# A change to a kernel

A Trainium2 kernel in raw Bass. Each change is traced through the code before it is run; then its result is given, and at the end why.

## The inputs

The reference program's inputs, by name, type and shape:

~~~text
L0_attn_x: float32 [2, 1024, 256]
L0_attn_norm_w: float32 [256]
L0_attn_norm_b: float32 [256]
L0_attn_x_proj_w: float32 [256, 256]
L0_attn_dt_proj_w: float32 [256, 128]
L0_attn_dt_proj_b: float32 [256]
L0_attn_A_log: float32 [256, 64]
L0_attn_D_param: float32 [256]
L0_attn_out_proj_w: float32 [256, 256]
L0_ffn_gate_w: float32 [64, 256]
L0_ffn_gate_bias: float32 [64]
L0_ffn_w_up_shared: float32 [256, 512]
L0_ffn_w_down_shared: float32 [512, 256]
L0_ffn_w1_experts: float32 [64, 256, 128]
L0_ffn_w2_experts: float32 [64, 128, 256]
~~~

## The kernel

This version passes the check below. Parts that the changes do not touch are left out, as marked.

~~~python
import numpy as np
import concourse.bass as bass
from concourse import mybir
from contextlib import ExitStack
P = 128
T = 2048
NBATCH = 2
L = T // NBATCH
D = 256
N = 64
RANK = 128
PERIOD = 64
EXPERTS, TOPK, GROUPS, TOPG = 64, 6, 8, 4
INTER, SHARED = 128, 512
SCALE = 2.5
EPS = 1e-5
BIG = 1e30
TT = T // P
BLK = 8
CH = D // BLK
PAIRS = CH // 2
SL = NBATCH * PAIRS
GRP = 8
PRE = 1
NPRE = PRE * SL
LATE = (BLK - 1) * SL + 7
COMB = 9
MBUF = 3
NPAIR = 80
SLOTS = SL // 2 * (BLK - 1 - PRE)
REST = 8
FIRST = 2
DEFER = 0
NMT = 2 * NPAIR
NXT = NMT
DLEAD, GLEAD, ULEAD = 2, 4, 3
SUB = 4
NPK = 4
NGS = 4
GSLEAD = 8
YPART = {1: (0, 6), 3: (6, 11), 5: (11, 16)}
assert LATE == (BLK - 1) * SL + GSLEAD - 1 and NMT >= (T * TOPK + EXPERTS * (P - 1)) // P
PARTS = 3
ROWS = PARTS * 2 * SUB
RING = 12
def state_space_and_experts(nc, x, xprojT, dtT, vecs, A_l, outT, gateT, gbias, w_up, w_down, w_exp, out):
    f32, bf16 = mybir.dt.float32, mybir.dt.bfloat16
    i32, u32 = mybir.dt.int32, mybir.dt.uint32
    ALU, ACT, AX = mybir.AluOpType, mybir.ActivationFunctionType, mybir.AxisListType
    ctx = ExitStack()
    with ctx:
        def sb(name, shape, dt=f32):
            return ctx.enter_context(nc.sbuf_tensor(name, shape, dt))
        def sem(name):
            return ctx.enter_context(nc.semaphore(name))
        pk_d = nc.dram_tensor("pk_d", (NBATCH * D // (2 * SUB), P, 512), bf16, kind="Internal").ap()
        xg_d = nc.dram_tensor("xg_d", (NXT * P, D), f32, kind="Internal").ap()
        xs_d = nc.dram_tensor("xs_d", (T, D), f32, kind="Internal").ap()
        yg_d = nc.dram_tensor("yg_d", (NMT * P, D), f32, kind="Internal").ap()
        g_d = nc.dram_tensor("g_d", (D, NBATCH, L), f32, kind="Internal").ap()
        ys_d = nc.dram_tensor("ys_d", (D, NBATCH, L), f32, kind="Internal").ap()
        map_d = nc.dram_tensor("map_d", (2 * P, 1), u32, kind="Internal").ap()
        X = sb("X", [P, TT, D])
        XN = sb("XN", [P, TT, D])
        xnT = sb("xnT", [P, 2, T])
        vec = sb("vec", [P, 2, 4])
        wn = sb("wn", [P, TT, TOPK])
        slot = sb("slot", [P, TOPK, TT], i32)
        emap = sb("emap", [1, 2 * P], u32)
        ident = sb("ident", [P, P])
# ... lines 71 to 73 left out
        CB = sb("CB", [P, NBATCH, PERIOD, 32])
        H = sb("H", [P, 2 * GRP, L])
        U = sb("U", [P, 4, L])
        GS = sb("GS", [P, 2, L])
        PK = sb("PK", [P, NPK, 512], bf16)
        sel = sb("sel", [P, SUB, P], bf16)
        YS = sb("YS", [P, 2, P])
        XG = sb("XG", [P, MBUF, 2, D])
        WE = sb("WE", [P, MBUF, 2, 2 * INTER + D])
        W1 = WE[:, :, :, 0:2 * INTER].rearrange("p a u (k i) -> p a u k i", k=2)
        W2 = WE[:, :, :, 2 * INTER:]
        XT = sb("XT", [P, 2, 2, P])
        RL = sb("RL", [P, 2, P])
        AS = sb("AS", [P, 2, P])
        YO = sb("YO", [P, MBUF, 2, D])
        ps = ctx.enter_context(nc.psum_tensor("ps", [P, 8, 512], f32))
# ... lines 90 to 101 left out
        prt = [flat(H[:, 9:10, :]), YO[:, 0:2, :, :].rearrange("p m u d -> p (m u d)").bitcast(bf16)
               .rearrange("p (a t) -> p a t", t=L)]
        gslot = [X[:, 4 * n:4 * n + 4, :].rearrange("p a d -> p (a d)") for n in range(NGS)]
        wup = WE[:, 0, :, :]
        wdn = WE[:, 1, :, :].rearrange("p u (k m) -> p (u k) m", k=2)
        hid = [WE[:, 2, 0, :], WE[:, 2, 1, :], XG[:, 0, :, :].rearrange("p u d -> p (u d)"),
               XG[:, 1, :, :].rearrange("p u d -> p (u d)")]
        shared_out = [RL[:, :, :].rearrange("p u t -> p (u t)"), AS[:, :, :].rearrange("p u t -> p (u t)"),
                      XG[:, 2, 0, :], XG[:, 2, 1, :]]
        wo = sb("wo", [P, 2, D])
        dwo = sb("dwo", [P, 2, D])
        yT = X[:, :, :].rearrange("p a d -> p (a d)").rearrange("p (h b t) -> p h b t", h=2, b=NBATCH)
        sc = U[:, 2, :]
        scb = U[:, 0, :]
        ra = U[:, 1, :]
        rb = H[:, 7, :]
        OH = [H[:, 8 + k // 2, k % 2 * 512:(k % 2 + 1) * 512].bitcast(bf16) for k in range(TOPK)]
        pos = H[:, 11, :]
        tot = H[:, 12, :]
# ... lines 121 to 142 left out
        x_again = sem("x_again")
# ... lines 144 to 149 left out
        consts = sem("consts")
# ... lines 151 to 186 left out
        slots_ready = sem("slots_ready")
# ... lines 188 to 205 left out
        moe_out = sem("moe_out")
        dwo_ready = sem("dwo_ready")
        y_turned = sem("y_turned")
        up_mm = sem("up_mm")
        up_relu = sem("up_relu")
        up_sq = sem("up_sq")
        fin_mm = sem("fin_mm")
        fin_free = sem("fin_free")
        comb = sem("comb")
        out_ready = sem("out_ready")
        s_acur = [sem(f"decay_rates_loaded{b}") for b in range(2)]
        s_pk = [sem(f"parts_loaded{n}") for n in range(NPK)]
        s_gs = [sem(f"g_rows_loaded{n}") for n in range(NGS)]
        g_stored = sem("g_stored")
        g_copied = sem("g_copied")
        ga_bcast = sem("ga_bcast")
        s_we = [sem(f"experts_loaded{b}") for b in range(MBUF)]
        sel_ready = sem("sel_ready")
        s_ys = [sem(f"y_stored{b}") for b in range(2)]
        s_mx = [sem(f"moe_loaded{b}") for b in range(MBUF)]
        s_mo = [sem(f"moe_stored{b}") for b in range(MBUF)]
        s_y = [sem(f"y_{k}_loaded") for k in ("first_half", "second_half", "last_block", "last_groups")]
        s_g = [sem(f"rows_gathered{b}") for b in range(RING)]
        s_os = [sem(f"out_stored{b}") for b in range(2)]
        def row(n):
            return WE[:, n % RING // 4, n % 4 // 2, n % 2 * D:(n % 2 + 1) * D]
        def at_least_0(value):
            return max(value, 0) if isinstance(value, int) else value
        def vector_tile(i):
            return i < NPRE or i >= LATE or i % 4 == 3
        def on_gpsimd(it, c):
            return not vector_tile(it * SL + c) if isinstance(it, int) else c % 4 != 3
        def by_gpsimd(it, c):
            if isinstance(it, int):
                return sum(not vector_tile(i) for i in range(it * SL + c))
            return (it - PRE) * (SL // 4 * 3) + c // 4 * 3 + min(c % 4, 3)
        def by_vector(it, c):
            if isinstance(it, int):
                return sum(vector_tile(i) for i in range(it * SL + c))
            return NPRE + (it - PRE) * (SL // 4) + c // 4
        def by_dma(it, c):
            if isinstance(it, int):
                return sum(not vector_tile(i) and i % 2 == 0 for i in range(it * SL + c))
            return (it - PRE) * (SL // 2) + (c + 1) // 2
        def by_act(it, c):
            if isinstance(it, int):
                return sum(not vector_tile(i) and i % 4 == 1 for i in range(it * SL + c))
            return (it - PRE) * (SL // 4) + (c + 2) // 4
        def dma_slot(c):
            return c // 2 % NGS
        def act_slot(c):
            return c // 4 % 2
        def g_rows_dma(it, c):
            return on_gpsimd(it, c) and c % 2 == 0
        def g_copy_act(it, c):
            return on_gpsimd(it, c) and c % 4 == 1
        def two_g(it, c):
            return isinstance(it, int) and (it * SL + c < NPRE or it * SL + c >= LATE)
        def half_g(it, c):
            return not two_g(it, c) and not on_gpsimd(it, c)
        def a_tile(c):
            return ps[:, 2 * (c % 2):2 * (c % 2) + 2, :].rearrange("p a c -> p (a c)")
        def copy_step(i, k):
            return {(NPRE + 1, 0): 28, (NPRE + 1, 1): 29, (NPRE + 5, 0): 30}.get((i, k), i - 8 + 2 * k)
        def copies(it, s):
            n = it * SL + s if isinstance(it, int) else 3 * SL + s
            return [(k, i - n + s) for i in range(n, n + 10) for k in range(2)
                    if NPRE <= i < LATE and i % 4 == 1 and copy_step(i, k) == n]
        def beyond(it, c):
            return isinstance(it, int) and it * SL + c >= BLK * SL
        PAIR_SLOT = [n for n in range(FIRST, SLOTS - 2) if (n - FIRST) % REST != REST - 1][:NPAIR]
        assert len(PAIR_SLOT) == NPAIR
        def pair_in(n):
            return PAIR_SLOT.index(n) if n in PAIR_SLOT else None
        def pairs_until(n):
            return sum(a <= n for a in PAIR_SLOT)
        block = ctx.enter_context(nc.Block())
        JOBS = ([(kind, 2 * g + h, who) for g in range(4) for kind, who in (("xn2T", "dve"), ("xnT", "act")) for h in range(2)]
                + [("dpre", q, "act") for q in range(3)] + [("dt", q, "dve") for q in range(2)]
                + [("dpre", 3, "act")] + [("dt", q, "dve") for q in range(2, 4)]
                + [("logit", q, "act") for q in range(2)] + [("B", q, "act") for q in range(4)]
                + [("C", q, "dve") for q in range(2)]
                + [("prefix", q, "act") for q in range(4)] + [("dt", q, "dve") for q in range(4, 8)])
        JN = {(k, q): n for n, (k, q, _) in enumerate(JOBS)}
        def bank_user(n):
            return n - 8 if n < 36 else n - 4
        def job_bank(n):
            return n % 8 if n < 36 else n - 36
        assert JN["prefix", 0] == 32 and JN["dt", 4] == 36 and [job_bank(JN["B", q]) for q in (2, 3)] == [4, 5]
        SH_FIRST, SH_LAST = 12, 26
        def shared_bank(step):
            return 4 + step % 2 if step < SH_LAST else 6
        def evac_no(n):
            return sum(1 for _, _, c in JOBS[:n + 1] if c == JOBS[n][2])
        @block.sync
        def _(sp):
# ... lines 302 to 316 left out
            def store_zeros(first, last):
                for c in range(first, last):
                    sp.dma_start(zr[:, 8 * c:8 * c + 8, :], zeros).then_inc(zeros_stored, 16)
# ... lines 320 to 325 left out
            def load_rates(block_no, b):
                sp.dma_start(Acur[:, b, :], Aneg[:, bass.ds(block_no * PAIRS, PAIRS)]).then_inc(s_acur[b], 16)
            def load_sub(block_no, q):
                sub = q // (PAIRS // SUB) * (D // (2 * SUB)) + q % (PAIRS // SUB)
                sp.dma_start(PK[:, q % NPK, :],
                             pk_d[bass.ds(block_no * (PAIRS // SUB) + sub, 1)].rearrange("s (c r) t -> (s r) c t", r=16))\
                    .then_inc(s_pk[q % NPK], 16)
            def load_g(block_no, c):
                b, pair = c // PAIRS % NBATCH, c % PAIRS
                for d2 in (1, 0):
                    sp.dma_start(gslot[dma_slot(c)][d2 * N:(d2 + 1) * N, :],
                                 g_d[bass.ds(block_no * CH + 2 * pair + d2, 1), b, :].broadcast_to((N, L)))\
                        .then_inc(s_gs[dma_slot(c)], 16)
            def store_parts(q, kind, split):
                h, b = q // 2, q % 2
                sp.wait_ge(split, q + 1)
                for a in range(PARTS):
                    src = prt[q % 2][:, kind, :] if a == 2 else prt3[q % 2][:, 2 * kind + a, :]
                    dst = pk_d.rearrange("s (c k f a) t -> (s c) k f a t", k=2, f=2, a=4)
                    c0 = b * D + h * P
                    sp.dma_start(dst[c0:c0 + P, kind, :, a], src.rearrange("p (f t) -> p f t", f=2))\
                        .then_inc(parts_stored, 16)
                if kind == 1:
                    sp.dma_start(g_d[h * P:(h + 1) * P, b, :], l_t[q % 2]).then_inc(g_stored, 16)
# ... lines 350 to 373 left out
            def load_inputs(p):
                sp.dma_start(XG[:, p % MBUF, :, :],
                             xg_d[p * 2 * P:(p + 1) * 2 * P, :].rearrange("(u p) d -> p u d", p=P))\
                    .then_inc(s_mx[p % MBUF], 16)
            def experts_of(p):
                return [sp.value_load(emap[0:1, bass.ds(p * 2 + u, 1)], min_val=0, max_val=EXPERTS - 1)
                        for u in range(2)]
            def load_weights(es, p):
                for u in range(2):
                    sp.dma_start(WE[:, p % MBUF, u, :],
                                 w_exp[bass.ds(es[u], 1)].rearrange("e p n -> (e p) n")).then_inc(s_we[p % MBUF], 16)
            def store_group(F, blk, s):
                par = s // GRP % 2
                sp.wait_ge(y_evac, F + 1)
                b, half = (s // PAIRS), (s // GRP) % 2
                for d2 in range(2):
                    dst = ys_d.rearrange("(k w g q) b (r c) -> k w b q r g c", k=BLK, w=2, q=2, r=PERIOD)
                    dst = dst[bass.ds(blk, 1), half, b, d2].rearrange("k r g c -> (k r) g c")
                    src = YS[d2:P - 1 + d2:2, par, :].rearrange("r (g c) -> r g c", g=GRP)
                    sp.dma_start(dst, src).then_inc(s_ys[par], 16)
            def body(it, moe):
                for s in range(SL):
                    if it == 0 and s == 20:
                        sp.wait_ge(sh_ready, TT)
                        sp.dma_start(xs_d.rearrange("(k p) d -> p k d", p=P), X[:, :, :]).then_inc(xs_stored, 16)
                    if it == PRE and s == 2 * FIRST - 4:
                        sp.wait_ge(scattered, 16 * TT * TOPK)
                        for p in range(MBUF):
                            load_inputs(p)
                            load_weights(experts_of(p), p)
                    if s % PAIRS == 0:
                        if not beyond(it, s + PAIRS):
                            sp.wait_ge(scan_done, it * SL + s)
                            load_rates(it + s // PAIRS, 1 - s // PAIRS)
                    if s % SUB == 0:
                        q = s // SUB + NPK - 1
                        if not beyond(it, q * SUB):
                            sp.wait_ge(dt_bcast, it * SL + (q - NPK + 1) * SUB + 1)
                            load_sub(it + q // (SL // SUB), q % (SL // SUB))
                    c = s + GSLEAD
                    if not beyond(it, c) and g_rows_dma(it, c):
                        n = by_gpsimd(it, c - 2 * NGS)
                        sp.wait_ge(xs_stored, 16)
                        if not isinstance(n, int) or it * SL + c - 2 * NGS >= NPRE:
                            sp.wait_ge(u_pool, n + 3)
                        load_g(it + c // SL, c % SL)
                    if s % GRP == GRP - 1:
                        F = it * 4 + s // GRP - 1
                        if not (isinstance(F, int) and F < 0):
                            ps_, pblk = ((s - GRP), it) if s >= GRP else (s - GRP + SL, it - 1)
                            store_group(F, pblk, ps_)
                    if it == BLK - 1 and s == 2 * GRP - 1:
                        sp.wait_ge(u_pool, by_gpsimd(BLK, 0) + 2)
                        for par in range(2):
                            sp.wait_ge(s_ys[par], 32 * ((BLK - 1) * 2))
                        sp.dma_start(yT[:, 0, :, :], ys_d[0:P, :, :]).then_inc(s_y[0], 16)
                        sp.dma_start(yT[0:P - CH, 1, :, :], ys_d[P:D - CH, :, :]).then_inc(s_y[1], 16)
                    if it == BLK - 1 and s == 26:
                        for par in range(2):
                            sp.wait_ge(s_ys[par], 32 * (BLK * 2 - 1))
                        sp.dma_start(yT[P - CH:, 1, 0, :], ys_d[D - CH:D, 0, :]).then_inc(s_y[2], 16)
                    if moe and s % 2 == 1:
                        n = (it - PRE) * (SL // 2) + s // 2
                        done, taken = pair_in(n - 2), pair_in(n)
                        if done is not None and done + MBUF < NPAIR:
                            es = experts_of(done + MBUF)
                            sp.wait_ge(moe_L2, done + 2)
                            load_weights(es, done + MBUF)
                        if taken is not None and taken + MBUF < NPAIR:
                            sp.wait_ge(moe_T, taken + 1)
                            load_inputs(taken + MBUF)
                        if done is not None:
                            sp.wait_ge(moe_out, done + 3)
                            sp.dma_start(yg_d[done * 2 * P:(done + 1) * 2 * P, :].rearrange("(u p) d -> p u d", p=P),
                                         YO[:, done % MBUF, :, :]).then_inc(s_mo[done % MBUF], 16)
# ... lines 449 to 469 left out
        def _(pool):
            nc.gpsimd.memset(CB[:, :, :, :], 0.0).then_inc(zero_set, 1)
            nc.gpsimd.memset(ident[:, :], 0.0).then_inc(pchain, 1)
            nc.gpsimd.memset(sel[:, :, :], 0.0).then_inc(pchain, 1)
            pool.wait_ge(pchain, 1)
            nc.gpsimd.affine_select(out=ident[:, :], in_=ident[:, :], compare_op=ALU.not_equal, fill=1.0,
                                    base=0, pattern=[[-1, P]], channel_multiplier=1).then_inc(consts, 1)
            nc.gpsimd.memset(tri, 1.0).then_inc(pchain, 1)
            nc.gpsimd.memset(ltri, 1.0).then_inc(pchain, 1)
            nc.gpsimd.memset(onesb, 1.0).then_inc(consts, 1)
            nc.gpsimd.memset(YS[:, 0, 0:1], 0.0).then_inc(u_pool, 2)
            nc.gpsimd.memset(YS[:, 0, 1:2], 0.0).then_inc(moe_L2, 1)
            nc.gpsimd.memset(YS[:, 0, 2:3], 0.0).then_inc(moe_out, 2)
            for par in range(MBUF):
                nc.gpsimd.memset(YS[:, 0, 3 + par:4 + par], 0.0).then_inc(s_mo[par], 16)
            nc.gpsimd.iota(iota_e, pattern=[[1, EXPERTS]], base=0, channel_multiplier=0,
                           allow_small_or_imprecise_dtypes=True).then_inc(consts, 1)
            nc.gpsimd.iota(pid, pattern=[[P, 2]], base=0, channel_multiplier=1,
                           allow_small_or_imprecise_dtypes=True).then_inc(consts, 1)
            pool.wait_ge(pchain, 4)
            tv = tri.rearrange("p (g h) -> p g h", g=GROUPS)
            nc.gpsimd.affine_select(out=tv, in_=tv, compare_op=ALU.is_gt, fill=0.0, base=0,
                                    pattern=[[1, GROUPS], [-1, GROUPS]], channel_multiplier=0)\
                .then_inc(consts, 1)
            nc.gpsimd.affine_select(out=ltri, in_=ltri, compare_op=ALU.is_gt, fill=0.0, base=0,
                                    pattern=[[1, P]], channel_multiplier=-1).then_inc(consts, 1)
            pool.wait_ge(consts, 6)
            for a in range(PARTS):
                for g in range(4):
                    pool.wait_ge(sel_ready, 4 * a + g)
                    v = sel[32 * g:32 * g + 32, :, :].rearrange("p j (h n) -> p j h n", h=2)
                    nc.gpsimd.affine_select(out=v, in_=v, compare_op=ALU.not_equal, fill=1.0, base=-2 * SUB * a,
                                            pattern=[[-2, SUB], [-1, 2], [0, N]], channel_multiplier=1)\
                        .then_inc(sel_ready, 1)
            pool.wait_ge(sel_ready, 4 * PARTS)
            def scatter(n):
                k, t = n // TT, n % TT
                pool.indirect_dma_start(xg_d, bass.IndirectOffsetOnAxis(ap=slot[:, k, t:t + 1].bitcast(u32), axis=0),
                                        XN[:, t, :], None).then_inc(scattered, 16)
            def body(it):
                for s in range(SL):
                    c = s + GLEAD
                    if not beyond(it, c) and on_gpsimd(it, c):
                        rows = gslot[dma_slot(c)] if g_rows_dma(it, c) else GS[:, act_slot(c), :]
                        if g_rows_dma(it, c):
                            pool.wait_ge(s_gs[dma_slot(c)], (by_dma(it, c) - dma_slot(c)) * 32 // NGS + 32)
                        else:
                            pool.wait_ge(g_copied, 2 * by_act(it, c) + 2)
                        pool.wait_ge(scan_done, it * SL + c - 3)
                        b = c // PAIRS % NBATCH
                        nc.gpsimd.tensor_tensor(U[:, c % 4, :], rows, B2[:, b * L:(b + 1) * L],
                                                ALU.mult).then_inc(u_pool, 1)
                    i = it * SL + c - NPRE
                    if 0 <= i < 4 * (DEFER // 3) and i % 4 != 2:
                        scatter(TT * TOPK - DEFER + i // 4 * 3 + min(i % 4, 2))
            def g_split(q, stage):
                h, b = q // 2, q % 2
                if stage == 0:
                    pool.wait_ge(dt_done, q + 1)
                    nc.gpsimd.tensor_tensor(l_t[b], z_t[b], xn2T[:, h, b * L:(b + 1) * L], ALU.mult).then_inc(g_done, 1)
                elif stage == 1:
                    pool.wait_ge(first_g, q + 1)
                    nc.gpsimd.tensor_tensor(u_t[b], l_t[b], prt3[b][:, 2, :], ALU.subtract).then_inc(rest_g, 1)
                else:
                    pool.wait_ge(second_g, q + 1)
                    nc.gpsimd.tensor_tensor(prt[b][:, 1, :], u_t[b], prt3[b][:, 3, :], ALU.subtract).then_inc(split_g, 1)
            def weight(k):
                pool.wait_ge(oh_ready, k + 1)
                if k >= 2:
                    pool.wait_ge(wn_summed, k - 1)
                nc.gpsimd.tensor_tensor(weighted[k % 2], OH[k], sc, ALU.mult).then_inc(oh_sc, 1)
            def position(k):
                pool.wait_ge(pos_ready, 1)
                pool.wait_ge(wn_summed, TOPK)
                nc.gpsimd.tensor_tensor(weighted[k // 2], OH[k], pos, ALU.mult).then_inc(oh_pos, 1)
            def add_shared(first, last):
                for t in range(first, last):
                    pool.wait_ge(sh_copied, t + 1)
                    nc.gpsimd.tensor_tensor(X[:, t, :], shared_out[t % 4], X[:, t, :], ALU.add).then_inc(sh_ready, 1)
            for stage in range(3):
# ... lines 550 to 556 left out
            add_shared(4, 8)
            pool.wait_ge(slots_ready, 1)
            pool.wait_ge(zeros_stored, 16 * (NXT // 8 + 4))
            for n in range(8):
                scatter(n)
# ... lines 562 to 567 left out
                scatter(n)
            add_shared(12, TT)
            for n in range(44, TT * TOPK - DEFER):
                scatter(n)
            for it in range(PRE):
                body(it)
            for it in range(PRE, BLK - 1):
                body(it)
            body(BLK - 1)
            for par in range(MBUF):
                pool.wait_ge(s_mo[par], 16 + 16 * len(range(par, NPAIR, MBUF)))
            for t in range(TT):
                for k in range(TOPK):
                    n = t * TOPK + k
                    pool.wait_ge(comb, at_least_0(n - RING + 1))
                    pool.indirect_dma_start(row(n), None, yg_d,
                                            bass.IndirectOffsetOnAxis(ap=slot[:, k, t:t + 1].bitcast(u32), axis=0))\
                        .then_inc(s_g[n % RING], 16)
        @block.scalar
        def _(act):
            act.wait_ge(stats_ready, 1)
            nc.scalar.activation(rstd[:, :, :], rtmp[:, :, :], ACT.Sqrt).then_inc(sqrt_ready, 1)
            for t in range(TT):
                act.wait_ge(xn_ready, t + 1)
                nc.scalar.activation(XN2[:, t, :], XN[:, t, :], ACT.Copy, scale=rstd[:, 1, t:t + 1]).then_inc(xn2_ready, 1)
            for q in range(8):
                act.wait_ge(job_done, JN["xnT", q] + 1)
# ... lines 595 to 597 left out
            for q in range(4):
                n = JN["dpre", q]
                act.wait_ge(job_done, n + 1)
                nc.scalar.copy(dpre[:, 512 * q:512 * q + 512], ps[:, job_bank(n), :]).then_inc(act_evac, 1)
            def log_of_one_plus(q):
                act.wait_ge(exp_ready, q + 1)
                if q >= 2:
                    act.wait_ge(g_stored, 16 * 2)
                nc.scalar.activation(l_t[q % 2], e_t[q % 2], ACT.Ln, bias=1.0).then_inc(ln_ready, 1)
            def exp_of(q):
                act.wait_ge(z_ready, q + 1)
                nc.scalar.activation(e_t[q % 2], e_t[q % 2], ACT.Exp).then_inc(exp_ready, 1)
            def first_part(q, kind):
                act.wait_ge(g_done if kind else dt_done, q + 1)
                if q >= 2:
                    act.wait_ge(parts_stored, 16 * 12)
                nc.scalar.copy(prt3[q % 2][:, 2 * kind, :], l_t[q % 2] if kind else z_t[q % 2])\
                    .then_inc(first_g if kind else first_t, 1)
            def second_part(q, kind):
                act.wait_ge(rest_g if kind else rest_t, q + 1)
                nc.scalar.copy(prt3[q % 2][:, 2 * kind + 1, :], u_t[q % 2] if kind else e_t[q % 2])\
                    .then_inc(second_g if kind else second_t, 1)
# ... lines 620 to 643 left out
            for h in range(2):
                nc.scalar.activation(dwo[:, h, :], wo[:, h, :], ACT.Copy, scale=vec[:, h, 3:4]).then_inc(dwo_ready, 1)
            def shared_steps(first, last):
                for s in range(first, last):
# ... lines 648 to 655 left out
                    else:
                        t = 4 * q + i - 4
                        act.wait_ge(sh_mm, t + 1)
                        act.wait_ge(sh_ready, at_least_0(t - 3))
                        nc.scalar.copy(shared_out[t % 4], bank[:, 0:D]).then_inc(sh_copied, 1)
            shared_steps(0, SH_FIRST)
            for q in range(4):
                n = JN["prefix", q]
                act.wait_ge(job_done, n + 1)
                dst = pos if q < 2 else tot
                nc.scalar.copy(dst[:, 512 * (q % 2):512 * (q % 2) + 512], ps[:, job_bank(n), :]).then_inc(act_evac, 1)
            shared_steps(SH_FIRST, 20)
            exp_of(2)
# ... lines 669 to 685 left out
            def decay(it, c):
                b, pair = c // PAIRS % NBATCH, c % PAIRS
                if pair == 0:
                    act.wait_ge(s_acur[b], (it + c // SL + 1) * 16)
                act.wait_ge(dt_bcast, it * SL + c + 1)
                nc.scalar.activation(a_tile(c), a_tile(c), ACT.Exp, scale=Acur[:, b, pair:pair + 1]).then_inc(a_ready, 1)
            def turn(h, b, first, last):
                yv = yT[:, h, b, :].rearrange("p (r c) -> p c r", r=PERIOD)[:, first:last, :]
                zv = xnT[:, h, b * L:(b + 1) * L].rearrange("p (c r) -> p c r", r=PERIOD)[:, first:last, :]
                nc.scalar.copy(zv, yv).then_inc(y_turned, 1)
            def evac_group(F, par):
                if isinstance(F, int) and F < 0:
                    return
                act.wait_ge(y_filled, F + 1)
                act.wait_ge(s_ys[par], at_least_0((F - par) * 16))
                nc.scalar.copy(YS[:, par, :], ps[:, 7, 0:P]).then_inc(y_evac, 1)
            def body(it, moe):
                for s in range(SL):
                    if not beyond(it, s + DLEAD):
                        decay(it, s + DLEAD)
                    if it == 0 and s % 2 == 1 and SH_LAST + s // 2 < 2 * TT:
                        shared_steps(SH_LAST + s // 2, SH_LAST + s // 2 + 1)
                    i = s // 2
                    n = (it - PRE) * (SL // 2) + i
                    done, middle, taken = ((pair_in(n - k) if moe and s % 2 == 0 else None) for k in (2, 1, 0))
                    if done is not None:
                        outputs(done)
                    if middle is not None:
                        m = middle + 1
                        act.wait_ge(moe_L1, m)
                        nc.scalar.activation(RL[:, :, :], ps[:, 4, 0:2 * P].rearrange("p (u t) -> p u t", u=2), ACT.Relu)\
                            .then_inc(moe_relu, 1)
                        act.wait_ge(moe_relu, m)
                        act.wait_ge(moe_L2, m)
                        nc.scalar.activation(AS[:, :, :], RL[:, :, :], ACT.Square).then_inc(moe_sq, 1)
                    if taken is not None:
                        act.wait_ge(moe_T, taken + 1)
                        nc.scalar.copy(XT[:, :, :, :].rearrange("p u k t -> p (u k t)"), ps[:, 6, :]).then_inc(moe_xT, 1)
                    for k, c in copies(it, s):
                        act.wait_ge(ga_bcast, 2 * by_act(it, c) + k + 1)
                        if k == 0 and not (isinstance(it, int) and it * SL + c - 8 < NPRE):
                            act.wait_ge(u_pool, by_gpsimd(it, c - 8) + 3)
                        nc.scalar.copy(GS[:, act_slot(c), 512 * k:512 * k + 512], ps[:, 5, :]).then_inc(g_copied, 1)
                    if it == BLK - 1 and s in (20, 21):
                        if s == 20:
                            act.wait_ge(s_y[0], 16)
                        turn(0, s - 20, 0, PERIOD // 4)
                    if it == BLK - 1 and s == SL - 1:
                        act.wait_ge(s_y[1], 16)
                        act.wait_ge(s_y[2], 16)
                        turn(1, 0, 0, PERIOD // 4)
                    if s % GRP == 5:
                        evac_group(it * 4 + s // GRP - 1, (s // GRP - 1) % 2)
            def outputs(p):
                act.wait_ge(moe_L2, p + 2)
                act.wait_ge(s_mo[p % MBUF], p // MBUF * 16 + 16)
                nc.scalar.copy(YO[:, p % MBUF, :, :].rearrange("p u d -> p (u d)"), ps[:, 6, :]).then_inc(moe_out, 1)
            for c in range(DLEAD):
                decay(0, c)
            for it in range(PRE):
                body(it, False)
            for it in range(PRE, BLK - 1):
                body(it, True)
            body(BLK - 1, False)
            evac_group(BLK * 4 - 1, 1)
            act.wait_ge(s_y[3], 32)
            for c in (0, 8):
                turn(1, 1, c, c + 8)
        @block.vector
        def _(dve):
            count = [0]
            def link(ins):
                count[0] += 1
                ins.then_inc(chain, 1)
                dve.wait_ge(chain, count[0])
            V = nc.vector
# ... lines 762 to 772 left out
            link(V.tensor_tensor(nwt[:, 0, :], nwt[:, 0, :], mv[:, :, 1], ALU.mult))
            V.tensor_scalar(rtmp[:, 1, :], nwt[:, 0, :], EPS, None, ALU.add).then_inc(stats_ready, 1)
            dve.wait_ge(sqrt_ready, 1)
            link(V.reciprocal(rstd[:, :, :], rstd[:, :, :]))
# ... lines 777 to 916 left out
            def summed(k, src):
                return V.tensor_reduce(rc[:, 256 + 16 * k:272 + 16 * k], t64(src), AX.X, ALU.add)
# ... lines 919 to 925 left out
            V.tensor_copy(slot[:, :, :], rc[:, 256:256 + 96].rearrange("p (k t) -> p k t", k=TOPK))\
                .then_inc(slots_ready, 1)
            dve.wait_ge(zeros_stored, 16 * (NXT // 8 + 4))
            for b in range(2):
# ... lines 930 to 934 left out
                V.tensor_copy(cv[N:P, :, 1:512:34], cp[N:P, :, :]).then_inc(dve_evac, 1)
            dve.wait_ge(slots_ready, 1)
            steps_of_two(1)
            dve.wait_ge(split_t, 4)
            dve.wait_ge(g_done, 4)
            def product(it, c, k):
                b = c // PAIRS % NBATCH
                if two_g(it, c):
                    dve.wait_ge(g_bcast, 2 * by_vector(it, c) + 2)
                    V.tensor_tensor(U[:, c % 4, :].rearrange("p (a c) -> p a c", a=2), ps[:, 4:6, :],
                                    B2[:, b * L:(b + 1) * L].rearrange("p (a c) -> p a c", a=2), ALU.mult)\
                        .then_inc(g_used, 2)
                else:
                    dve.wait_ge(g_bcast, 2 * by_vector(it, c) + k + 1)
                    V.tensor_tensor(U[:, c % 4, 512 * k:512 * k + 512], ps[:, 4, :],
                                    B2[:, b * L + 512 * k:b * L + 512 * k + 512], ALU.mult).then_inc(g_used, 1)
            def scan(it, s):
# ... lines 952 to 955 left out
                if s % GRP == 0:
                    dve.wait_ge(y_filled, at_least_0(it * 4 + s // GRP - 1))
                if on_gpsimd(it, s):
                    dve.wait_ge(u_pool, by_gpsimd(it, s) + 3)
# ... lines 960 to 962 left out
                V.tensor_tensor_scan(H[:, (s // GRP % 2) * GRP + s % GRP, :],
                                     a_tile(s), U[:, s % 4, :], 0.0, ALU.mult, ALU.add).then_inc(scan_done, 1)
            def body(it, moe):
                for s in range(SL):
                    scan(it, s)
                    if not beyond(it, s + 1) and half_g(it, s + 1):
                        product(it, s + 1, 1)
                    if not beyond(it, s + ULEAD) and not on_gpsimd(it, s + ULEAD):
                        product(it, s + ULEAD, 0)
                    if isinstance(it, int) and it == BLK - 1 and s >= COMB:
                        for n in range(TT * TOPK * (s - COMB) // (SL - COMB), TT * TOPK * (s - COMB + 1) // (SL - COMB)):
                            combine(n)
            def combine(n):
                t, k = n // TOPK, n % TOPK
                dve.wait_ge(s_g[n % RING], 16 * (n // RING + 1))
                if n:
                    dve.wait_ge(comb, n)
                else:
                    dve.wait_ge(x_again, 16)
                V.scalar_tensor_tensor(XN[:, t, :], row(n), wn[:, t, k:k + 1], XN[:, t, :], ALU.mult, ALU.add)\
                    .then_inc(comb, 1)
            for c in range(ULEAD):
                product(0, c, 0)
            for it in range(PRE):
                body(it, False)
            for it in range(PRE, BLK - 1):
                body(it, True)
            body(BLK - 1, False)
            dve.wait_ge(comb, TT * TOPK)
            for t in range(TT):
                dve.wait_ge(fin_mm, t + 1)
                V.tensor_tensor(XN[:, t, :], ps[:, t % 7, 0:D], XN[:, t, :], ALU.add)\
                    .then_inc(out_ready, 1)
        @block.tensor
        def _(pe):
            mm = nc.tensor.matmul
            def shared_step(s):
                q, i = s // 8, s % 8
                o = ps[:, shared_bank(s), :]
                if s > SH_LAST:
                    if i <= 4:
                        pe.wait_ge(up_sq, 4 * q + i)
                    else:
                        pe.wait_ge(sh_copied, 4 * q + i - 4)
                elif i < 2:
                    pe.wait_ge(sh_copied, at_least_0(4 * q - 2 + i + 1))
                elif i < 6:
                    pe.wait_ge(up_sq, 4 * q + i - 1)
                else:
                    pe.wait_ge(sh_copied, 4 * q + i - 5)
                if i < 4:
                    for k in range(2):
                        ins = nc.tensor.matmul(o, wup[:, k, i * P:(i + 1) * P], xnT[:, k, 512 * q:512 * q + 512],
                                               start=(k == 0), stop=(k == 1))
                    ins.then_inc(up_mm, 1)
                else:
                    pe.wait_ge(up_sq, 4 * q + 4)
                    for k in range(4):
                        nc.tensor.matmul(o[:, 0:D], hid[k][:, (i - 4) * P:(i - 3) * P], wdn[:, k, :],
                                         start=(k == 0), stop=False)
                    t = 4 * q + i - 4
                    pe.wait_ge(dwo_ready, 2)
                    for h in range(2):
                        ins = nc.tensor.matmul(o[:, 0:D], xnT[:, h, t * P:(t + 1) * P], dwo[:, h, :],
                                               start=False, stop=(h == 1))
                    ins.then_inc(sh_mm, 1)
            for n, (kind, q, _) in enumerate(JOBS):
# ... lines 1030 to 1040 left out
                if kind in ("xnT", "xn2T"):
                    if n == 0:
                        pe.wait_ge(consts, 1)
                    src = XN if kind == "xnT" else XN2
                    h, g4 = q % 2, q // 2
# ... lines 1046 to 1085 left out
            def y_rows(F, s, first, last):
                b = s // PAIRS
                hb = H[:, (s // GRP % 2) * GRP:(s // GRP % 2) * GRP + GRP, :]\
                    .rearrange("p g (c r) -> p g c r", r=PERIOD)
                if first == 0:
                    pe.wait_ge(scan_done, (F + 1) * GRP)
                    pe.wait_ge(y_evac, F)
                for i in range(first, last):
                    for j in range(4):
                        o = ps[32 * j:32 * j + 32, 7, 0:P].rearrange("p (g c) -> p g c", g=GRP)
                        ins = mm(o, CB[:, b, 16 * j + i, :], hb[:, :, :, 16 * j + i], start=(i == 0), stop=(i == 15))
                if last == 16:
                    ins.then_inc(y_filled, 1)
            def parts_for(it, c):
                q = c // SUB
                pe.wait_ge(s_pk[q % NPK], (it * (SL // SUB // NPK) + q // NPK + 1) * 16)
            def spread(g, c, bank):
                return mm(ps[:, bank, :], sel[32 * g:32 * g + ROWS, c % SUB, :],
                          PK[32 * g:32 * g + ROWS, c // SUB % NPK, :], start=True, stop=True)
            def bcast_dt(it, c):
                parts_for(it, c)
                pe.wait_ge(scan_done, at_least_0(it * SL + c - 1))
                spread(0, c, 2 * (c % 2))
                spread(1, c, 2 * (c % 2) + 1).then_inc(dt_bcast, 1)
            def bcast_g(it, c, k):
                v = by_vector(it, c)
                parts_for(it, c)
                if two_g(it, c):
                    pe.wait_ge(g_used, 2 * v)
                    if it * SL + c >= LATE:
                        pe.wait_ge(moe_relu, NPAIR)
                        pe.wait_ge(g_copied, 2 * by_act(BLK, 0))
                    spread(2, c, 4)
                    spread(3, c, 5).then_inc(g_bcast, 2)
                else:
                    pe.wait_ge(g_used, 2 * v + k)
                    spread(2 + k, c, 4).then_inc(g_bcast, 1)
            def bcast_ga(it, c, k):
                a = by_act(it, c)
                parts_for(it, c)
                if isinstance(it, int) and it * SL + c == NPRE + 1:
                    pe.wait_ge(g_used, 2 * NPRE)
                if k or not isinstance(a, int) or a:
                    pe.wait_ge(g_copied, 2 * a + k)
                spread(2 + k, c, 5).then_inc(ga_bcast, 1)
            def body(it, moe):
                for s in range(SL):
                    i = s // 2
                    n = (it - PRE) * (SL // 2) + i
                    done, middle, taken = ((pair_in(n - k) if moe and s % 2 == 0 else None) for k in (2, 1, 0))
                    if not beyond(it, s + DLEAD):
                        bcast_dt(it, s + DLEAD)
                    for k, c in ((1, s + 2), (0, s + GLEAD)):
                        if not beyond(it, c) and half_g(it, c):
                            if moe and pairs_until(n - 1):
                                pe.wait_ge(moe_relu, pairs_until(n - 1))
                            elif isinstance(it, int) and it == BLK - 1:
                                pe.wait_ge(moe_relu, NPAIR)
                            bcast_g(it, c, k)
                    if s % 2 == 1:
                        for k, c in copies(it, s):
                            bcast_ga(it, c, k)
                    if done is not None:
                        second_layer(done, pairs_until(n - 1))
                    if middle is not None:
                        c = s + 3 - s % 4
                        pe.wait_ge(g_used, 2 * by_vector(it, c) + 1 + s % 4 // 2)
                        pe.wait_ge(moe_xT, middle + 1)
                        pe.wait_ge(s_we[middle % MBUF], middle // MBUF * 32 + 32)
                        for u in range(2):
                            for k in range(2):
                                ins = mm(ps[:, 4, u * P:(u + 1) * P], W1[:, middle % MBUF, u, k, :], XT[:, u, k, :],
                                         start=(k == 0), stop=(k == 1))
                        ins.then_inc(moe_L1, 1)
                    if taken is not None:
                        pe.wait_ge(s_mx[taken % MBUF], taken // MBUF * 16 + 16)
                        pe.wait_ge(moe_out, pairs_until(n - 2) + 2)
                        for k in range(4):
                            ins = nc.tensor.transpose(ps[:, 6, k * P:(k + 1) * P],
                                                      XG[:, taken % MBUF, k // 2, k % 2 * P:(k % 2 + 1) * P], ident[:, :])
                        ins.then_inc(moe_T, 1)
                    F = it * 4 + s // GRP - 1
                    if not (isinstance(F, int) and F < 0) and s % GRP in YPART:
                        y_rows(F, (s // GRP * GRP - GRP) % SL, *YPART[s % GRP])
                    if not beyond(it, s + GLEAD) and two_g(it, s + GLEAD):
                        bcast_g(it, s + GLEAD, 0)
                    if it == 0 and s % 2 == 0 and SH_LAST + s // 2 < 2 * TT:
                        shared_step(SH_LAST + s // 2)
                    if s % 2 == 0:
                        for k, c in copies(it, s):
                            bcast_ga(it, c, k)
            def second_layer(p, copied):
                pe.wait_ge(moe_sq, p + 1)
                pe.wait_ge(moe_xT, copied)
                for u in range(2):
                    ins = mm(ps[:, 6, u * D:(u + 1) * D], AS[:, u, :], W2[:, p % MBUF, u, :], start=True, stop=True)
                ins.then_inc(moe_L2, 1)
            pe.wait_ge(sel_ready, 12)
            bcast_g(0, 0, 0)
            for c in range(DLEAD):
                bcast_dt(0, c)
            for c in range(1, GLEAD):
                bcast_g(0, c, 0)
            for it in range(PRE):
                body(it, False)
            for it in range(PRE, BLK - 1):
                body(it, True)
            body(BLK - 1, False)
            def project(t, h):
                return mm(ps[:, t % 7, 0:D], xnT[:, h, t * P:(t + 1) * P], wo[:, h, :], start=(h == 0), stop=(h == 1))
            y_rows(BLK * 4 - 1, SL - GRP, 0, 16)
            pe.wait_ge(g_used, 2 * by_vector(BLK, 0))
            pe.wait_ge(g_copied, 2 * by_act(BLK, 0))
            pe.wait_ge(moe_out, NPAIR + 2)
            pe.wait_ge(y_turned, 3)
            for t in range(TT // 2):
                pe.wait_ge(out_ready, at_least_0(t - 6))
                project(t, 0)
                project(t, 1).then_inc(fin_mm, 1)
            for t in range(TT // 2, TT - 1):
                pe.wait_ge(out_ready, t - 6)
                project(t, 0)
            for t in range(TT // 2, TT - 1):
                pe.wait_ge(y_turned, 4 + t // 12)
                project(t, 1).then_inc(fin_mm, 1)
            pe.wait_ge(out_ready, TT - 7)
            project(TT - 1, 0)
            project(TT - 1, 1).then_inc(fin_mm, 1)
def kernel(**inputs):
# ... lines 1215 to 1219 left out
    def rows(m):
        return m.reshape(2, P, -1).transpose(1, 0, 2)
# ... lines 1222 to 1237 left out
    args = [nc.dram_tensor(k, v.shape, mybir.dt.from_np(v.dtype), kind="ExternalInput").ap() for k, v in arrays.items()]
    args.append(nc.dram_tensor("out_dram", (T, D), mybir.dt.float32, kind="ExternalOutput").ap())
# ... lines 1240 to 1243 left out
~~~

## The check

Each version is built for the chip and then run in the instruction-level simulator with its race detector on. The run must end, and the outputs must be finite and agree with the reference within bounds. A version can fail by a data race, a semaphore race, a deadlock, NaN or inf, wrong values, a read of memory that it has not written, or a refusal by the build. The simulator fills memory that was never written with NaN and refuses most reads of bytes that still belong to an earlier tile.

## Change 1, to the kernel above

~~~diff
--- before.py
+++ after.py
@@ -24,11 +24,13 @@
 PRE = 1
 NPRE = PRE * SL
 LATE = (BLK - 1) * SL + 7
-COMB = 9
+COMB = 2
+ON_PE = 4
+EARLY = 12
 MBUF = 3
 NPAIR = 80
 SLOTS = SL // 2 * (BLK - 1 - PRE)
-REST = 8
+REST = 14
 FIRST = 2
 DEFER = 0
 NMT = 2 * NPAIR
@@ -108,6 +110,7 @@
                XG[:, 1, :, :].rearrange("p u d -> p (u d)")]
         shared_out = [RL[:, :, :].rearrange("p u t -> p (u t)"), AS[:, :, :].rearrange("p u t -> p (u t)"),
                       XG[:, 2, 0, :], XG[:, 2, 1, :]]
+        scaled = [XT[:, u, k, :] for u in range(2) for k in range(2)] + [RL[:, 0, :], RL[:, 1, :], AS[:, 0, :], AS[:, 1, :]]
         wo = sb("wo", [P, 2, D])
         dwo = sb("dwo", [P, 2, D])
         yT = X[:, :, :].rearrange("p a d -> p (a d)").rearrange("p (h b t) -> p h b t", h=2, b=NBATCH)
@@ -212,6 +215,8 @@
         fin_mm = sem("fin_mm")
         fin_free = sem("fin_free")
         comb = sem("comb")
+        scaled_ident = sem("scaled_ident")
+        rows_summed = sem("rows_summed")
         out_ready = sem("out_ready")
         s_acur = [sem(f"decay_rates_loaded{b}") for b in range(2)]
         s_pk = [sem(f"parts_loaded{n}") for n in range(NPK)]
@@ -279,6 +284,12 @@
             return PAIR_SLOT.index(n) if n in PAIR_SLOT else None
         def pairs_until(n):
             return sum(a <= n for a in PAIR_SLOT)
+        def rows_in(s):
+            return [((s - COMB) // 2, ON_PE // 2 * (s % 2) + k) for k in range(ON_PE // 2)] if COMB <= s < COMB + 2 * TT else []
+        def sums(t):
+            return ps[:, 6, 0:D]
+        def added(t, k):
+            return 3 * t + k - ON_PE + 1
         block = ctx.enter_context(nc.Block())
         JOBS = ([(kind, 2 * g + h, who) for g in range(4) for kind, who in (("xn2T", "dve"), ("xnT", "act")) for h in range(2)]
                 + [("dpre", q, "act") for q in range(3)] + [("dt", q, "dve") for q in range(2)]
@@ -522,6 +533,21 @@
                     i = it * SL + c - NPRE
                     if 0 <= i < 4 * (DEFER // 3) and i % 4 != 2:
                         scatter(TT * TOPK - DEFER + i // 4 * 3 + min(i % 4, 2))
+                    n = it * SL + c - (LATE - EARLY)
+                    if n == 0:
+                        for par in range(MBUF):
+                            pool.wait_ge(s_mo[par], 16 + 16 * len(range(par, NPAIR, MBUF)))
+                    if 0 <= n < EARLY:
+                        gather(n)
+            def gather(n):
+                t, k = n // TOPK, n % TOPK
+                if t >= 2 and k < ON_PE:
+                    pool.wait_ge(rows_summed, t - 1)
+                elif t >= 2:
+                    pool.wait_ge(comb, added(t - 2, k))
+                pool.indirect_dma_start(row(n), None, yg_d,
+                                        bass.IndirectOffsetOnAxis(ap=slot[:, k, t:t + 1].bitcast(u32), axis=0))\
+                    .then_inc(s_g[n % RING], 16)
             def g_split(q, stage):
                 h, b = q // 2, q % 2
                 if stage == 0:
@@ -574,15 +600,8 @@
             for it in range(PRE, BLK - 1):
                 body(it)
             body(BLK - 1)
-            for par in range(MBUF):
-                pool.wait_ge(s_mo[par], 16 + 16 * len(range(par, NPAIR, MBUF)))
-            for t in range(TT):
-                for k in range(TOPK):
-                    n = t * TOPK + k
-                    pool.wait_ge(comb, at_least_0(n - RING + 1))
-                    pool.indirect_dma_start(row(n), None, yg_d,
-                                            bass.IndirectOffsetOnAxis(ap=slot[:, k, t:t + 1].bitcast(u32), axis=0))\
-                        .then_inc(s_g[n % RING], 16)
+            for n in range(EARLY, TT * TOPK):
+                gather(n)
         @block.scalar
         def _(act):
             act.wait_ge(stats_ready, 1)
@@ -693,6 +712,15 @@
                 yv = yT[:, h, b, :].rearrange("p (r c) -> p c r", r=PERIOD)[:, first:last, :]
                 zv = xnT[:, h, b * L:(b + 1) * L].rearrange("p (c r) -> p c r", r=PERIOD)[:, first:last, :]
                 nc.scalar.copy(zv, yv).then_inc(y_turned, 1)
+            def scale_ident(m):
+                t, k = m // ON_PE, m % ON_PE
+                if m == 0:
+                    act.wait_ge(consts, 1)
+                    act.wait_ge(slots_ready, 1)
+                if t >= 2:
+                    act.wait_ge(rows_summed, t - 1)
+                nc.scalar.activation(scaled[m % len(scaled)], ident[:, :], ACT.Copy, scale=wn[:, t, k:k + 1])\
+                    .then_inc(scaled_ident, 1)
             def evac_group(F, par):
                 if isinstance(F, int) and F < 0:
                     return
@@ -734,6 +762,9 @@
                         act.wait_ge(s_y[1], 16)
                         act.wait_ge(s_y[2], 16)
                         turn(1, 0, 0, PERIOD // 4)
+                    if it == BLK - 1:
+                        for t, k in rows_in(s + 1):
+                            scale_ident(t * ON_PE + k)
                     if s % GRP == 5:
                         evac_group(it * 4 + s // GRP - 1, (s // GRP - 1) % 2)
             def outputs(p):
@@ -747,6 +778,8 @@
             for it in range(PRE, BLK - 1):
                 body(it, True)
             body(BLK - 1, False)
+            for t, k in rows_in(SL + 1):
+                scale_ident(t * ON_PE + k)
             evac_group(BLK * 4 - 1, 1)
             act.wait_ge(s_y[3], 32)
             for c in (0, 8):
@@ -969,18 +1002,27 @@
                         product(it, s + 1, 1)
                     if not beyond(it, s + ULEAD) and not on_gpsimd(it, s + ULEAD):
                         product(it, s + ULEAD, 0)
-                    if isinstance(it, int) and it == BLK - 1 and s >= COMB:
-                        for n in range(TT * TOPK * (s - COMB) // (SL - COMB), TT * TOPK * (s - COMB + 1) // (SL - COMB)):
-                            combine(n)
-            def combine(n):
-                t, k = n // TOPK, n % TOPK
+                    if it == BLK - 1:
+                        two_of_a_row_block(s)
+            def combine(t, k):
+                n = t * TOPK + k
                 dve.wait_ge(s_g[n % RING], 16 * (n // RING + 1))
-                if n:
-                    dve.wait_ge(comb, n)
+                if t == 0 and k == ON_PE:
+                    dve.wait_ge(x_again, 16)
                 else:
-                    dve.wait_ge(x_again, 16)
+                    dve.wait_ge(comb, added(t, k) - 1)
                 V.scalar_tensor_tensor(XN[:, t, :], row(n), wn[:, t, k:k + 1], XN[:, t, :], ALU.mult, ALU.add)\
                     .then_inc(comb, 1)
+            def two_of_a_row_block(s):
+                t = (s - COMB) // 2
+                if COMB <= s < COMB + 2 * TT:
+                    if t and s % 2 == 0:
+                        add_sum(t - 1)
+                    combine(t, ON_PE + s % 2)
+            def add_sum(t):
+                dve.wait_ge(rows_summed, t + 1)
+                dve.wait_ge(comb, 3 * t + 2)
+                V.tensor_tensor(XN[:, t, :], sums(t), XN[:, t, :], ALU.add).then_inc(comb, 1)
             for c in range(ULEAD):
                 product(0, c, 0)
             for it in range(PRE):
@@ -988,7 +1030,8 @@
             for it in range(PRE, BLK - 1):
                 body(it, True)
             body(BLK - 1, False)
-            dve.wait_ge(comb, TT * TOPK)
+            add_sum(TT - 1)
+            dve.wait_ge(comb, 3 * TT)
             for t in range(TT):
                 dve.wait_ge(fin_mm, t + 1)
                 V.tensor_tensor(XN[:, t, :], ps[:, t % 7, 0:D], XN[:, t, :], ALU.add)\
@@ -1171,9 +1214,23 @@
                         bcast_g(it, s + GLEAD, 0)
                     if it == 0 and s % 2 == 0 and SH_LAST + s // 2 < 2 * TT:
                         shared_step(SH_LAST + s // 2)
+                    if it == BLK - 1:
+                        for t, k in rows_in(s):
+                            add_row(t, k)
                     if s % 2 == 0:
                         for k, c in copies(it, s):
                             bcast_ga(it, c, k)
+            def add_row(t, k):
+                n = t * TOPK + k
+                if n == 0:
+                    pe.wait_ge(moe_out, NPAIR + 2)
+                if t and k == 0:
+                    pe.wait_ge(comb, 3 * t)
+                pe.wait_ge(scaled_ident, t * ON_PE + k + 1)
+                pe.wait_ge(s_g[n % RING], 16 * (n // RING + 1))
+                ins = mm(sums(t), scaled[(t * ON_PE + k) % len(scaled)], row(n), start=(k == 0), stop=(k == ON_PE - 1))
+                if k == ON_PE - 1:
+                    ins.then_inc(rows_summed, 1)
             def second_layer(p, copied):
                 pe.wait_ge(moe_sq, p + 1)
                 pe.wait_ge(moe_xT, copied)
@@ -1193,6 +1250,9 @@
             body(BLK - 1, False)
             def project(t, h):
                 return mm(ps[:, t % 7, 0:D], xnT[:, h, t * P:(t + 1) * P], wo[:, h, :], start=(h == 0), stop=(h == 1))
+            for s in (SL, SL + 1):
+                for t, k in rows_in(s):
+                    add_row(t, k)
             y_rows(BLK * 4 - 1, SL - GRP, 0, 16)
             pe.wait_ge(g_used, 2 * by_vector(BLK, 0))
             pe.wait_ge(g_copied, 2 * by_act(BLK, 0))
@@ -1200,6 +1260,8 @@
             pe.wait_ge(y_turned, 3)
             for t in range(TT // 2):
                 pe.wait_ge(out_ready, at_least_0(t - 6))
+                if t == 6:
+                    pe.wait_ge(comb, 3 * TT)
                 project(t, 0)
                 project(t, 1).then_inc(fin_mm, 1)
             for t in range(TT // 2, TT - 1):
~~~

### Trace

1. The diff, hunk by hunk.
 - Constants: COMB 9→2, new ON_PE=4 and EARLY=12, REST 8→14.
 - `scaled`: eight [128,128] fp32 views over XT (4), RL (2) and AS (2).
 - Semaphores `scaled_ident` and `rows_summed`.
 - Helpers `rows_in`, `sums` (PSUM bank 6, columns 0:256) and `added`.
 - Pool: 12 gathers move into `body`, and the rest follow through `gather`. The `comb` wait per gather becomes `rows_summed` or `comb`.
 - ScalarE: `scale_ident` in the last block, plus one tail call.
 - VectorE: `combine` only for k=4,5, plus `add_sum` and new `comb` counts. The tail gets `add_sum(TT - 1)` and a wait for 48.
 - TensorE: `add_row` in the last block, a tail loop over `(SL, SL + 1)`, and a wait `comb` 48 before project 6.

2. Constants. CH=32, PAIRS=16, SL=32, NPRE=32, LATE=231, TT=16, SLOTS=96. PAIR_SLOT takes n from 2 to 93 without (n-2)%14==13. That skips six of 92 and leaves 86, cut to 80. The last is n=87, so the assert holds. Pair 79 is `done` at slot 89, which is it=6, i=9, s=18. MoE therefore ends inside block 6. Longer runs of adjacent pairs still pass through the waits counted by `pairs_until`.

3. Early gathers. `n = it*SL + c - 219` with c=s+4 gives n=0 at it=6, s=23 and n=11 at it=7, s=2. Can a gather overwrite expert weights still in use? At n==0 the pool waits `s_mo[par]` for 16+16·27, 16+16·27 and 16+16·26. Each store follows `moe_out`, which follows `moe_L2`, so PE has finished with all of WE and yg_d is complete. Can this wait block the engines that must fill it? SP issues the last store at it=6, s=19. By then the pool has already done product c=27, ahead of what s=19 needs. It closes.

4. Ring reuse. `row(n)` has 12 slots, and slot (t,k) returns at t+2. For k<4 the gather waits `rows_summed` t-1, which is the sum of block t-2. For k=4, t=2 it waits `comb` 1, and for k=5 it waits 2. `added(t,4)=3t+1`, `added(t,5)=3t+2` and `add_sum(t)` gives 3t+3. The counts match, and each `s_g` slot has one gather in flight.

5. `scaled` operands. Act writes XT first at it=7, s=1, since `rows_in(2)` gives (0,0) and (0,1). Act itself passed `moe_L2` 81 in `outputs(79)`, so PE's reads of XT and AS are over. RL's last reader was Act's own Square, whose result PE consumed before that `moe_L2`. Reuse at m+8 waits `rows_summed` t-1, as needed. `ident` is covered by `consts`. `wn` is covered by `slots_ready`, provided its last write precedes that copy; part of that code is left out. A [P,1] SBUF scale is legal for an activation. In `add_row` both operands are fp32 in SBUF and the output is 256 fp32 in one bank.

6. Bank 6. `add_row(0,0)` waits `moe_out` 82, so Act's last read of bank 6 is finished. Later `start=(k == 0)` matmuls wait `comb` 3t, which is `add_sum(t-1)`. The Trainium skill's PSUM page says a first matmul clears the written-bits of its whole bank, and matmuls in between go to banks 0–5 and 7, so the open group survives. Project t=6 lands in bank 6 and waits `comb` 48.

7. First trips in block 7. Vector s=2: combine(0,4), after `x_again`, giving comb 1. That load's place in SP's code is left out. s=3: combine(0,5), comb 2. s=4: add_sum(0) waits `rows_summed` 1 from PE s=3, then comb 3, then combine(1,4) gives 4. PE s=4 issues bcast_dt(6) and bcast_g(8) before add_row(1,0). bcast_g(8) needs product(7), which vector issues at s=4 before add_sum(0). No cycle appears here.

8. Middle trip. s=16: t=7, so add_sum(6) gives comb 21, then combine(7,4) waits 21 and gives 22. PE add_row(7,0) waits 21. Act prepared (7,0) at s=15 after `rows_summed` 6, reached at PE s=15. This is consistent.

9. Last trips. The schedule spans `COMB <= s < COMB + 2 * TT`, or s=2..33, while `body` runs s=0..31. Do all engines run s=32 and 33?
 - Act: s=31 gives `rows_in(32)` = (15,0),(15,1), and the tail runs `rows_in(SL + 1)` = (15,2),(15,3). Complete.
 - PE: `for s in (SL, SL + 1)` runs add_row(15,0..3). Complete.
 - Vector: s=30 runs add_sum(13), giving comb 42, then combine(14,4), giving 43. s=31 runs combine(14,5), giving 44. The body ends there. The tail printed right after `body(BLK - 1, False)` is `add_sum(TT - 1)` and then `dve.wait_ge(comb, 3 * TT)`. `two_of_a_row_block(32)` would issue add_sum(14) and combine(15,4), and `two_of_a_row_block(33)` would issue combine(15,5). Neither call exists.

10. Consequence. `comb` stops at 44, and only these vector instructions increment it. PE's tail add_row(15,0) executes `pe.wait_ge(comb, 3 * t)` with 45, which never comes, so `rows_summed` stops at 15. Vector's add_sum(15) executes `dve.wait_ge(rows_summed, t + 1)` with 16, which never comes. Its second wait, `comb` 47, would fail too, as would 48. Could the hunk hide a call? Its context lines are contiguous around `body(BLK - 1, False)`, and the function has no other caller.

11. Does anything else fail sooner? Pool's last gathers for t=15 wait `rows_summed` 14 and `comb` `added(13,4)`=40 and `added(13,5)`=41, and all are reached. Nothing in the earlier trips reads stale or unordered bytes. The kernel should run through the last block and then stop.

12. Weighing. The riskier-looking new accesses (WE gathers, scaled identities, bank 6) are closed by the `s_mo`, `moe_out`/`moe_L2`, `rows_summed` and `comb` waits. The missing vector steps for s=32 and 33 are certain on every schedule: TensorE waits for `comb` 45 and VectorE for `rows_summed` 16, with neither able to move. The forecast is a deadlock at the tail.

Verdict before the run: it deadlocks (chance of passing: 3 in 100).

### Result

The version deadlocked.

~~~text
DeadlockException: Deadlock detected!
simulate(): machine quiescent with 5 timeline(s) still parked — deadlock:
  Core 0: PE waits for DVE, DVE waits for PE.
  Core 0: PE is stuck at I-14482 (EventSemaphore, just before kernel.py:1231): comb (Sem180) is 44 and must be >= 45. DVE I-8436 (TensorTensor, kernel.py:1025) would add 1, but comes 1 instruction after I-8435, where DVE is stuck.
  Core 0: DVE is stuck at I-8435 (EventSemaphore, just before kernel.py:1025): rows_summed (Sem182) is 15 and must be >= 16. PE I-14492 (Matmult, kernel.py:1231) would add 1, but comes 7 instructions after I-14482, where PE is stuck.
  Core 0: PL is stuck at I-14633 (EventSemaphore, just after kernel.py:548): barrier_Pool_Activation_PE_DVE_SP_gather (Sem96) is 0 and must be >= 4. SP I-14630 (Drain) would add 1, but comes 25 instructions after I-3431, where SP is stuck; 3 more instructions would add to it.
  Core 0: SP is stuck at I-3431 (DMACopy, kernel.py:404): y_evac (Sem165) is 31 and must be >= 32. ACT I-6797 (TensorCopy, kernel.py:729) would add 1, but comes 1 instruction after I-6796, where ACT is stuck.
  Core 0: ACT is stuck at I-6796 (EventSemaphore, just before kernel.py:729): y_filled (Sem164) is 31 and must be >= 32. PE I-14558 (Matmult, kernel.py:1139) would add 1, but comes 72 instructions after I-14482, where PE is stuck.
~~~

## Trying a fix

Steps 9 and 10 found it: VectorE never runs `two_of_a_row_block` for 32 and 33. The message agrees: PE is stuck with `comb` at 44, needing 45, and DVE with `rows_summed` at 15, needing 16. The repair must supply both calls before `add_sum(TT - 1)`.

~~~diff
--- before.py
+++ after.py
@@ -1031,4 +1031,6 @@
                 body(it, True)
             body(BLK - 1, False)
+            for s in (SL, SL + 1):
+                two_of_a_row_block(s)
             add_sum(TT - 1)
             dve.wait_ge(comb, 3 * TT)
~~~

The call for 32 finds `rows_summed` at 15 and `comb` at 44, so `add_sum(14)` gives 45, which frees PE, and `combine(15, 4)` gives 46. The call for 33 gives 47, and `add_sum(15)` gives the 48 that VectorE and project 6 await. No barrier or buffer is added. The remaining risk is a race or a wrong value in the projection tail, which the deadlock kept from running, or in left-out lines; the counts there agree. Chance of passing: 88 in 100.

The patched version passed the check.

The run confirms that the two VectorE calls end the deadlock and that the projection tail behind them passes the check; the patched version was not run on a chip. The patch cures the fault: it performs the missing additions and leaves every wait as it was. It gives up nothing of the change and adds no order between engines that the schedule did not already call for.

## Why change 1 failed

`rows_in` and `two_of_a_row_block` share one range, which runs past the steps of `body`, so every engine that takes part must issue the overhanging steps after it. Before the change the combines were spread by `// (SL - COMB)`, which placed the last of them at the last step of `body`.

By the code's own counts a chip would hang as well; the Trainium skill's page on debugging hangs names unsatisfiable semaphore waits as a usual cause.

The trace in hindsight. The forecast was right, by the right cause; steps 9 and 10 decided it. Two details are false, though neither touches the verdict. Step 3 says that the pool has done product c=27 before its wait, but tile 27 of block 6 has index 219, and `i % 4 == 3` makes it a vector tile; the pool's last product before the wait is c=26. Step 8 says that `rows_summed` 6 is reached at PE s=15, but block 5 is completed at s=13, and s=15 gives 7. The result bears out step 11's claim that nothing stops sooner: the failing run reached the tail without an earlier report. Step 5 leans on left-out code for the last write of `wn`, and step 7 on SP's left-out load behind `x_again`. The patched version keeps the early gathers, the scaled identities and the bank 6 sums, and passed the check.

To carry over. When work is spread over loop steps whose range runs past the loop's end, check that every engine taking part, not just most of them, issues the overhanging steps after the loop, and compare the final semaphore counts.
